# A change to a kernel

A Trainium2 kernel in raw Bass. Each change is traced through the code before it is run; then its result is given, and at the end why.

## The inputs

From the reference program:

~~~python
kernel_name = 'mk_vit_tower_cls_d1_tok_img256_3d28b0'
~~~

The reference program's inputs, by name, type and shape:

~~~text
x: float32 [2, 64, 64, 256]
cls_tok: float32 [1, 1, 256]
L0_tok_qkv_w: float32 [768, 256]
L0_tok_qkv_b: float32 [768]
L0_tok_proj_w: float32 [256, 256]
L0_tok_proj_b: float32 [256]
L0_attn_ke_w1: float32 [256, 256]
L0_attn_ke_b1: float32 [256]
L0_attn_ke_w2: float32 [256, 16]
L0_attn_ke_b2: float32 [16]
L0_attn_qe_w1: float32 [256, 256]
L0_attn_qe_b1: float32 [256]
L0_attn_qe_w2: float32 [256, 16]
L0_attn_qe_b2: float32 [16]
L0_attn_v_w: float32 [256, 256]
L0_attn_v_b: float32 [256]
L0_attn_out_ln_g: float32 [256]
L0_attn_out_ln_b: float32 [256]
L0_attn_out_w: float32 [256, 256]
L0_attn_out_b: float32 [256]
L0_attn_set_weights: float32 [4]
L0_attn_pos_weight: float32 []
L0_attn_gate_w1: float32 [256, 128]
L0_attn_gate_b1: float32 [128]
L0_attn_gate_w2: float32 [128, 1]
L0_attn_gate_b2: float32 [1]
L0_attn_lke_w1: float32 [256, 256]
L0_attn_lke_b1: float32 [256]
L0_attn_lke_w2: float32 [256, 16]
L0_attn_lke_b2: float32 [16]
L0_attn_surprise_scale: float32 []
L0_attn_surprise_bias: float32 []
L0_attn_resonance_scale: float32 []
L0_attn_resonance_threshold: float32 []
L0_attn_ltm_weight: float32 []
L0_attn_pos_freqs: float32 [16]
L0_attn_ltm_binding_mem: complex64 [16, 256]
L0_attn_ltm_count: float32 []
L0_ffn_attention_mask: float32 [8, 1, 1, 4096]
L0_ffn_wr: float32 [256, 1]
L0_ffn_br: float32 [1]
L0_ffn_w1: float32 [256, 1024]
L0_ffn_b1: float32 [1024]
L0_ffn_w2: float32 [1024, 256]
L0_ffn_b2: float32 [256]
~~~

## The kernel

This version passes the check below. Parts that the changes do not touch are left out, as marked.

~~~python
from contextlib import ExitStack
import numpy as np
import concourse.bass as bass
from concourse import mybir
ALU = mybir.AluOpType
ACT = mybir.ActivationFunctionType
AX_X = mybir.AxisListType.X
F32 = mybir.dt.float32
F32R = mybir.dt.float32r
BF16 = mybir.dt.bfloat16
I32 = mybir.dt.int32
P = 128
B, IMG, DIM = 2, 64, 256
KC = DIM // P
WIN, HEADS = 8, 8
HD = DIM // HEADS
WTOK = WIN * WIN
NPAIR = B * IMG * IMG // P
UNIT = 4
NUNIT = NPAIR // UNIT
UTOK = UNIT * P
TPB = IMG * IMG // P
# ... lines 23 to 26 left out
C_ID, C_TRI, C_STRICT, C_ONES = 0, P, 2 * P, 3 * P
# ... lines 28 to 39 left out
C_LOW = C_HIGH + COLS
C_BASE = C_LOW + COLS
NPLACE = C_BASE + B * PACK
def after(eng, sem, value):
    if not isinstance(value, int) or value > 0:
        eng.wait_ge(sem, value)
HI, LO = 0, 1
def high(ap):
    return ap.bitcast(F32)
def parts(f):
    return f(HI), f(LO)
def product(nc, out, lhs, rhs, start, stop):
    nc.tensor.matmul(out, lhs[HI], rhs[HI], start=start, stop=False)
    nc.tensor.matmul(out, lhs[HI], rhs[LO], start=False, stop=False)
    return nc.tensor.matmul(out, lhs[LO], rhs[HI], start=False, stop=stop)
def tokenizer(nc, g, a):
    with ExitStack() as ctx:
        sb = lambda name, shape, dt=F32: ctx.enter_context(nc.sbuf_tensor(name, shape, dt))
        sem = lambda name: ctx.enter_context(nc.semaphore(name))
        spare = g["V"]
        at = [0]
        def early(n, m):
            at[0] += n * m
            return spare[:, at[0] - n * m:at[0]].rearrange("p (k n) -> p k n", n=m)
        wqkv = early(KC, 3 * DIM)
        enc_w = [early(n, m) for n, m in ((KC, NHID * P), (KC, DIM), (NHID, NCOL))]
        wqkv_hl = sb("wqkv_hl", [P, 2, KC, 3 * DIM], F32R)
        wproj = sb("wproj", [P, KC, DIM])
        x_t, enc_hl = a["x_t"], (g["enc_w1"], g["enc_wv"], g["enc_w2"])
        xt = early(UNIT, KC * P).rearrange("p j (k n) -> p j k n", k=KC)
        xt_hl = sb("xt_hl", [P, 2, 2, KC, P], F32R)
        rope_c, rope_s, qk_rot = (early(1, 2 * DIM)[:, 0] for _ in range(3))
        q_t = sb("q_t", [P, KC, P])
        k_blk = early(KC, 8 * WTOK).rearrange("p k (w h n) -> p k w h n", w=2, h=4)
        v_half = early(UNIT, 2 * P).rearrange("p j (w n) -> p j w n", w=2)
        probs = sb("probs", [P, HEADS, WTOK])
        smax = sb("smax", [P, HEADS])
        ssum = sb("ssum", [P, HEADS])
        sinv = sb("sinv", [P, HEADS])
        p_t = sb("p_t", [P, 4, 2, WTOK])
        o_t = early(KC, UTOK)
        enc_loaded, enc_high = sem("enc_loaded"), sem("enc_high")
        w_loaded, w_high, w_split, x_high, x_split = sem("w_loaded"), sem("w_high"), sem("w_split"), sem("x_high"), sem("x_split")
        x_loaded = [sem(f"x_loaded{j}") for j in range(UNIT)]
        qk_ready, v_ready, tq_ready, sc_ready = sem("qk_ready"), sem("v_ready"), sem("tq_ready"), sem("sc_ready")
        pt_ready, av_ready, proj_ready = sem("pt_ready"), sem("av_ready"), sem("proj_ready")
        rope_done, rope_added, v_copied, qt_copied = sem("rope_done"), sem("rope_added"), sem("v_copied"), sem("qt_copied")
        kblk_done, max_done, sub_done, exp_done, sum_done = sem("kblk_done"), sem("max_done"), sem("sub_done"), sem("exp_done"), sem("sum_done")
        inv_done = sem("inv_done")
        p_ready, pt_copied, out0_copied, out1_copied = sem("p_ready"), sem("pt_copied"), sem("out0_copied"), sem("out1_copied")
        h_copied = sem("h_copied")
        ps_qk, ps_v, ps_tq, ps_sc, ps_pt, ps_av0, ps_av1, ps_proj = g["bank"]
        const, h, raw = g["const"], g["h"], g["raw"]
        ident = const[:, C_ID:C_ID + P]
        cos = const[:, C_COS:C_COS + HD]
        sin = const[:, C_SIN:C_SIN + HD]
        ones3, bias3 = g["ones3"], g["bias3"]
        LAST = NPAIR
        def live(s, lag):
            return not isinstance(s, int) or 0 <= s - lag < LAST
        def steps(eng, step):
            for s in range(2 * UNIT):
                step(s, s % UNIT, s // UNIT)
            with eng.Fori(2, NUNIT) as u:
                for j in range(UNIT):
                    step(u * UNIT + j, j, u)
            for s in range(LAST, LAST + 4):
                step(s, s % UNIT, NUNIT)
        def split_steps(eng, step):
            for s in range(UNIT):
                step(s, s, 0)
            with eng.Fori(1, NUNIT - 1) as u:
                for j in range(UNIT):
                    step(u * UNIT + j, j, u)
            for s in range(LAST - UNIT, LAST + 4):
                step(s, s % UNIT, s // UNIT)
        def next_x(s, j, u, split):
            if not isinstance(s, int) or s + 1 < LAST:
                split(s + 1, (j + 1) % UNIT, u + (j + 1) // UNIT)
        def o_rows(q, c, pair):
# ... lines 120 to 127 stand in the diff
                sp.dma_start(wqkv[:, :, :], a["qkv_w"].rearrange("(k p) n -> p k n", p=P)).then_inc(w_loaded, 16)
                sp.dma_start(wproj[:, :, :], a["proj_w"].rearrange("(k p) n -> p k n", p=P)).then_inc(w_loaded, 16)
                for j in range(UNIT):
                    sp.dma_start(xt[:, j, :, :], x_t[:, 0:1, j * P:(j + 1) * P]
                                 .rearrange("(k p) a n -> p k (a n)", p=P)).then_inc(x_loaded[j], 16)
                for w, name in zip(enc_w, ("enc_w1", "enc_wv", "enc_w2")):
                    sp.dma_start(w[:, :, :], a[name].rearrange("(k p) n -> p k n", p=P)).then_inc(enc_loaded, 16)
                with sp.Fori(1, NUNIT) as u:
                    for j in range(UNIT):
                        sp.wait_ge(x_split, u * UNIT + j - 3)
                        sp.dma_start(xt[:, j, :, :], x_t[:, bass.ds(u, 1), j * P:(j + 1) * P]
                                     .rearrange("(k p) a n -> p k (a n)", p=P)).then_inc(x_loaded[j], 16)
            @block.tensor
            def _(pe):
                pe.wait_ge(w_loaded, 32)
                pe.wait_ge(w_split, 1)
                def project(u, half):
                    if half:
                        pe.wait_ge(h_copied, (u - 1) * 2 + half)
                    for i in range(2):
                        po, tile = ps_proj[:, i * DIM:(i + 1) * DIM], 2 * half + i
                        for k in range(KC):
                            nc.tensor.matmul(po, o_t[:, k, tile * P:(tile + 1) * P], wproj[:, k, :], start=(k == 0), stop=False)
                        t = nc.tensor.matmul(po, ones3[:, :], bias3[:, 3 * DIM:4 * DIM], start=False, stop=True)
                    t.then_inc(proj_ready, 1)
                def step(s, j, u):
                    if live(s, 1):
                        pe.wait_ge(rope_added, s)
                        after(pe, kblk_done, s - 1)
                        for c in range(4):
                            t = nc.tensor.transpose(ps_tq[:, c * P:(c + 1) * P], qk_rot[:, c * P:(c + 1) * P], ident)
                        t.then_inc(tq_ready, 1)
                    if live(s, 0):
                        pe.wait_ge(x_split, s + 1)
                        after(pe, rope_done, s)
                        for k in range(KC):
# ... lines 164 to 184 stand in the diff
                        after(pe, sub_done, s - 1)
                        for w in range(2):
                            for c in range(KC):
                                t = nc.tensor.matmul(ps_sc[w * WTOK:(w + 1) * WTOK, :].rearrange("p (t c n) -> p t c n", t=4, c=KC)[:, :, c, :],
# ... lines 189 to 213 stand in the diff
                    if live(s, 1):
                        dve.wait_ge(tq_ready, s)
                        dve.wait_ge(qt_copied, s)
                        after(dve, sc_ready, s - 1)
                        for c in range(KC):
                            kt = ps_tq[:, (2 + c) * P:(3 + c) * P].rearrange("p (w n) -> p w n", w=2)
                            mask = const[:, C_HEAD:C_HEAD + 4]
                            t = nc.vector.tensor_tensor(k_blk[:, c, :, :, :], kt.unsqueeze(2).to_broadcast([P, 2, 4, WTOK]),
                                                        mask.unsqueeze(1).unsqueeze(3).to_broadcast([P, 2, 4, WTOK]), ALU.mult)
                        t.then_inc(kblk_done, 1)
                    if live(s, 0):
                        dve.wait_ge(qk_ready, s + 1)
                        after(dve, rope_added, s)
                        z = ps_qk[:, :].rearrange("p (a n) -> p a n", n=HD)
                        nc.vector.tensor_tensor(rope_c.rearrange("p (a n) -> p a n", n=HD), z,
                                                cos.unsqueeze(1).to_broadcast([P, 2 * HEADS, HD]), ALU.mult)
                        rs = rope_s.rearrange("p (a n) -> p a n", n=HD)
                        for e in range(2):
# ... lines 232 to 237 stand in the diff
                        nc.vector.tensor_reduce(smax[:, :], sc, AX_X, ALU.max).then_inc(max_done, 1)
                        dve.wait_ge(max_done, s)
# ... lines 240 to 255 stand in the diff
                        nc.vector.tensor_reduce(ssum[:, :], probs[:, :, :], AX_X, ALU.add).then_inc(sum_done, 1)
                        dve.wait_ge(sum_done, s)
# ... lines 258 to 263 stand in the diff
            @block.gpsimd
            def _(pool):
                def low_x(s, j, u):
                    pool.wait_ge(x_high, s + 1)
                    nc.gpsimd.tensor_tensor(xt_hl[:, j % 2, LO], xt[:, j], high(xt_hl[:, j % 2, HI]), ALU.subtract).then_inc(x_split, 1)
                def step(s, j, u):
                    next_x(s, j, u, low_x)
                    if live(s, 0):
                        pool.wait_ge(rope_done, s + 1)
                        after(pool, tq_ready, s)
                        nc.gpsimd.tensor_tensor(qk_rot, rope_c, rope_s, ALU.add).then_inc(rope_added, 1)
                    if live(s, 1):
                        pool.wait_ge(inv_done, s)
                        nc.gpsimd.tensor_tensor(probs[:, :, :], probs[:, :, :], sinv[:, :].unsqueeze(2).to_broadcast([P, HEADS, WTOK]),
                                                ALU.mult).then_inc(p_ready, 1)
                low_x(0, 0, 0)
                split_steps(pool, step)
                for i in range(len(enc_w)):
                    pool.wait_ge(enc_high, i + 1)
                    nc.gpsimd.tensor_tensor(enc_hl[i][:, LO], enc_w[i][:, :, :], high(enc_hl[i][:, HI]), ALU.subtract)
            @block.scalar
            def _(act):
                act.wait_ge(w_loaded, 32)
                nc.scalar.activation(wqkv_hl[:, HI], wqkv[:, :, :], ACT.Copy).then_inc(w_high, 1)
                def move_h(u, half):
                    act.wait_ge(proj_ready, (u - 1) * 2 + half + 1)
                    nc.scalar.activation(h[:, bass.ds(((u - 1) * 2 + half) * 2 * DIM, 2 * DIM)], ps_proj[:, :], ACT.Copy).then_inc(h_copied, 1)
                def high_x(s, j, u):
                    act.wait_ge(x_loaded[j], u * 16 + 16)
                    after(act, v_ready, s - 1)
                    nc.scalar.activation(xt_hl[:, j % 2, HI], xt[:, j], ACT.Copy).then_inc(x_high, 1)
                def step(s, j, u):
                    next_x(s, j, u, high_x)
                    if live(s, 1):
# ... lines 298 to 303 stand in the diff
                        for c in range(KC):
                            for w in range(2):
# ... lines 306 to 313 stand in the diff
                        nc.scalar.activation(p_t[:, :, :, :], ps_pt[:, :].rearrange("p (c w n) -> p c w n", c=4, w=2), ACT.Copy).then_inc(pt_copied, 1)
# ... lines 315 to 329 stand in the diff
                            nc.scalar.activation(part[:, HI], w, ACT.Copy).then_inc(enc_high, 1)
                high_x(0, 0, 0)
                split_steps(act, step)
NHID = 7
PLANES, SETS = 16, 4
JOINT = PLANES // SETS
NPH = 2 * (JOINT + PLANES) + PLANES
COL_K, COL_Q, COL_L, COL_G = 0, JOINT + PLANES, 2 * (JOINT + PLANES), NPH
NCOL = NPH + 1
KF = 2 * (JOINT + PLANES)
PF = 2 * PLANES
LT = P - PF
MAGIC = 1.5 * 2.0 ** 23
PI = float(np.float32(np.pi))
def normaliser(nc, g, block_name):
    with ExitStack() as ctx:
        sb = lambda name, shape, dt=F32: ctx.enter_context(nc.sbuf_tensor(name + block_name, shape, dt))
        sem = lambda name: ctx.enter_context(nc.semaphore(name + block_name))
        raw, mean, rstd = g["raw"], g["mean"], g["rstd"]
        view = raw[:, :].rearrange("p (t f) -> p t f", f=6)
        dif, var = sb("dif", [P, NT]), sb("var", [P, NT])
        step_done, var_ready, std_ready = sem("ln_step_done"), sem("var_ready"), sem("std_ready")
        with nc.Block() as block:
            @block.vector
            def _(dve):
                nc.vector.tensor_tensor(mean[:, :], view[:, :, 1], view[:, :, 4], ALU.add)
                nc.vector.tensor_tensor(dif[:, :], view[:, :, 1], view[:, :, 4], ALU.subtract)
                nc.vector.tensor_tensor(var[:, :], view[:, :, 2], view[:, :, 5], ALU.add).then_inc(step_done, 1)
                dve.wait_ge(step_done, 1)
                nc.vector.tensor_scalar(mean[:, :], mean[:, :], 0.5, None, ALU.mult)
                nc.vector.tensor_tensor(dif[:, :], dif[:, :], dif[:, :], ALU.mult)
                nc.vector.tensor_scalar(var[:, :], var[:, :], 1.0 / DIM, EPS, ALU.mult, ALU.add).then_inc(step_done, 1)
                dve.wait_ge(step_done, 2)
                nc.vector.scalar_tensor_tensor(out=var[:, :], in0=dif[:, :], scalar=0.25, in1=var[:, :],
                                               op0=ALU.mult, op1=ALU.add).then_inc(var_ready, 1)
                dve.wait_ge(std_ready, 1)
                nc.vector.reciprocal(rstd[:, :], var[:, :])
            @block.scalar
            def _(act):
                act.wait_ge(var_ready, 1)
                nc.scalar.activation(var[:, :], var[:, :], ACT.Sqrt).then_inc(std_ready, 1)
def encoders(nc, g, a):
    with ExitStack() as ctx:
        sb = lambda name, shape, dt=F32: ctx.enter_context(nc.sbuf_tensor(name, shape, dt))
        sem = lambda name: ctx.enter_context(nc.semaphore(name))
        EU, RING, BUF = 2, 4, 3
        SPLIT = NHID - 1
        UNITS, ETOK = NPAIR // EU, EU * P
        w1, wv, w2 = g["enc_w1"], g["enc_wv"], g["enc_w2"]
        b1 = sb("enc_b1", [P, NHID])
        b2 = sb("enc_b2", [NCOL, 2])
        xn = sb("xn", [P, EU, DIM])
        xn_t = sb("xn_t", [P, 2, KC, ETOK], F32R)
        hid = sb("hid", [P, BUF, ETOK])
        hid_hl = sb("hid_hl", [P, 2, SPLIT, ETOK], F32R)
        ph_t = sb("ph_t", [P, ETOK])
        b_loaded, b2_ready = sem("enc_b_loaded"), sem("b2_ready")
        xn_ready, xt_ready, xt_high, xt_split = sem("xn_ready"), sem("xt_ready"), sem("xt_high"), sem("xt_split")
        hid_ready, gelu_done, hid_high, hid_split = sem("hid_ready"), sem("gelu_done"), sem("hid_high"), sem("hid_split")
        v_ready, v_copied = sem("ev_ready"), sem("ev_copied")
        l2_begun = sem("l2_begun")
        l2_ready, tanh_done, pht_ready, ph_copied = sem("l2_ready"), sem("tanh_done"), sem("pht_ready"), sem("ph_copied")
        ps_t, ps_v, ps_l2, ps_ph = g["bank"][0:4]
        ring = g["bank"][4:8]
        h, V, th, mean, rstd, ident = g["h"], g["V"], g["th"], g["mean"], g["rstd"], g["const"][:, C_ID:C_ID + P]
        ones3, bias3 = g["ones3"], g["bias3"]
        is_cls = lambda u: isinstance(u, int) and u == UNITS
        first = lambda u: isinstance(u, int) and u == 0
        tiles = lambda u: 1 if is_cls(u) else EU
        def tokens(u, ap):
            return ap[:, :].rearrange("p (k n) -> p k n", k=KC)[:, :, 0:tiles(u) * P]
        def order(eng, unit):
            unit(0)
            with eng.Fori(1, UNITS - 1) as u:
                unit(u)
            unit(UNITS - 1)
            unit(UNITS)
        with nc.Block() as block:
            @block.sync
            def _(sp):
                for dst, src in ((b1[:, :], a["enc_b1"]), (b2[:, :], a["enc_b2"])):
                    sp.dma_start(dst, src).then_inc(b_loaded, 16)
            @block.vector
            def _(dve):
# ... lines 414 to 436 left out
                def unit(u):
# ... lines 438 to 452 left out
                    nc.vector.tensor_copy(V[:, bass.ds(u * EU * DIM, n)], ps_v[:, 0:n]).then_inc(v_copied, 1)
# ... lines 454 to 456 left out
            def _(act):
                def high_xt(u):
# ... lines 459 to 461 left out
                    nc.scalar.activation(xn_t[:, HI, :, 0:n], tokens(u, ps_t), ACT.Copy).then_inc(xt_high, 1)
                def high_hid(u, c):
# ... lines 464 to 467 left out
                    nc.scalar.activation(hid_hl[:, HI, c % SPLIT, 0:n], hid[:, c % BUF, 0:n], ACT.Copy).then_inc(hid_high, 1)
# ... lines 469 to 495 left out
            def _(pe):
                def turn(u):
                    pe.wait_ge(xn_ready, u + 1)
                    after(pe, xt_split, u)
                    for k in range(KC):
                        for i in range(tiles(u)):
                            t = nc.tensor.transpose(ps_t[:, (k * EU + i) * P:(k * EU + i + 1) * P], xn[:, i, k * P:(k + 1) * P], ident)
                    t.then_inc(xt_ready, 1)
                def turn_phases(u):
                    pe.wait_ge(tanh_done, u + 1)
                    after(pe, ph_copied, u)
                    for i in range(tiles(u)):
                        t = nc.tensor.transpose(ps_ph[:, i * P:(i + 1) * P], ph_t[:, i * P:(i + 1) * P], ident)
                    t.then_inc(pht_ready, 1)
                def unit(u):
# ... lines 511 to 530 left out
                    after(pe, v_copied, u)
# ... lines 532 to 550 left out
def prologue(nc, g, a):
    with ExitStack() as ctx:
        sb = lambda name, shape, dt=F32: ctx.enter_context(nc.sbuf_tensor(name, shape, dt))
        sem = lambda name: ctx.enter_context(nc.semaphore(name))
# ... lines 555 to 660 left out
def phasors(nc, g):
    with ExitStack() as ctx:
        sb = lambda name, shape, dt=F32: ctx.enter_context(nc.sbuf_tensor(name, shape, dt))
        sem = lambda name: ctx.enter_context(nc.semaphore(name))
# ... lines 665 to 677 left out
        with nc.Block() as block:
            @block.vector
            def _(dve):
# ... lines 681 to 689 left out
                for q, c in enumerate((COL_K, COL_Q)):
# ... lines 691 to 696 left out
                for q, c in enumerate((COL_K, COL_Q)):
# ... lines 698 to 708 left out
                half = 2 * JOINT * TPB
                for b in range(B):
                    n = V.tensor_tensor_scan(tot[:, b * half:(b + 1) * half], const[:, C_SEG:C_SEG + half],
                                             ps_tot[:, b * half:(b + 1) * half], 0.0, ALU.mult, ALU.add)
# ... lines 713 to 743 left out
            def _(act):
# ... lines 745 to 749 left out
                nc.scalar.activation(g["jcls"][:, :].rearrange("p (c f) -> p c f", c=2), trig[:, CLS, :, 0:JOINT], ACT.Copy).then_inc(trig_ready, 1)
# ... lines 751 to 757 left out
            def _(pe):
                pe.wait_ge(trig_ready, 2)
                for b in range(B):
                    for c in range(2):
                        keys = trig[:, b * TPB:(b + 1) * TPB, c, COL_K:COL_K + JOINT].rearrange("p t f -> p f t")
                        at = (b * 2 + c) * JOINT * TPB
                        for dst, col in ((ps_pre, C_STRICT), (ps_tot, C_ONES)):
                            n = nc.tensor.matmul(dst[:, at:at + JOINT * TPB], const[:, col:col + P], keys, start=True, stop=True)
                n.then_inc(sums_ready, 1)
def retrieval(nc, g, a):
    with ExitStack() as ctx:
        sb = lambda name, shape, dt=F32: ctx.enter_context(nc.sbuf_tensor(name, shape, dt))
        sem = lambda name: ctx.enter_context(nc.semaphore(name))
        kq, st, post, trig, V, h, raw = g["kq"], g["st"], g["post"], g["trig"], g["V"], g["h"], g["raw"]
        wg, gg, sc, const, wout, ones3, bias3 = g["wg"], g["gg"], g["sc"], g["const"], g["wout"], g["ones3"], g["bias3"]
        ident = const[:, C_ID:C_ID + P]
# ... lines 774 to 800 left out
        def live(s, lag, n):
            return not isinstance(s, int) or 0 <= s - lag < n
        def two_before(no, t):
            return no if isinstance(t, int) and t == 0 else no - 1
        with nc.Block() as block:
# ... lines 806 to 818 left out
            def _(pool):
                def wide(column):
                    return column.unsqueeze(2).to_broadcast([P, 2, KF // 2])
                def step(n0, t0, s, n, b, q):
                    if live(s, 0, n):
# ... lines 824 to 826 left out
                        if isinstance(s, int) and s == 0:
# ... lines 828 to 830 left out
                        elif not (isinstance(s, int) and s < 3):
# ... lines 832 to 843 left out
            def _(pe):
                def step(n0, t0, s, n, b, q):
                    m = q % 2
                    if live(s, 0, n):
# ... lines 848 to 850 left out
                        nc.tensor.transpose(ps_kq[:, 0:P], kq[:, q, 0, :], ident)
                        nc.tensor.transpose(ps_kq[:, P:2 * P], kq[:, q, 1, :], ident).then_inc(kqt_ready, 1)
                    if b is not None and isinstance(s, int) and s == 2:
# ... lines 854 to 857 left out
                    if live(s, 2, n):
# ... lines 859 to 870 left out
                    if live(s, 1, n):
# ... lines 872 to 875 left out
                    if live(s, 3, n):
# ... lines 877 to 879 left out
                        for k in range(KC):
                            x = nc.tensor.transpose(ps_yt[:, k * P:(k + 1) * P], y[:, 1 - m, k * P:(k + 1) * P], ident)
                        x.then_inc(yt_ready, 1)
                    if live(s, 4, n):
# ... lines 884 to 891 left out
            def _(act):
                def step(n0, t0, s, n, b, q):
                    m = q % 2
                    if b is not None and isinstance(s, int) and s == 2:
                        act.wait_ge(state_ready, b * STATES + 1)
                        nc.scalar.activation(st[0:LT, 0, :], ps_state[0:LT, 0:DIM], ACT.Copy).then_inc(state_copied, 1)
                    if live(s, 0, n):
# ... lines 899 to 901 left out
                        nc.scalar.activation(kq_t[:, m, :, :], ps_kq[:, 0:2 * P].rearrange("p (c n) -> p c n", c=2), ACT.Copy).then_inc(kqt_copied, 1)
                    if live(s, 2, n):
                        no, t = n0 + s - 2, s - 2
                        if b is not None:
                            act.wait_ge(state_ready, b * STATES + t + 2)
                            nc.scalar.activation(st[0:LT, 1 - m, :], ps_state[0:LT, 0:DIM], ACT.Copy).then_inc(state_copied, 1)
# ... lines 908 to 910 left out
                    if live(s, 3, n):
# ... lines 912 to 914 left out
                        nc.scalar.activation(y_t[:, 1 - m, :, :], ps_yt[:, 0:DIM].rearrange("p (k n) -> p k n", k=KC), ACT.Copy).then_inc(yt_copied, 1)
                order(act, step)
            @block.vector
            def _(dve):
# ... lines 919 to 928 left out
                def step(n0, t0, s, n, b, q):
                    behind = live(s, 4, n) and not (isinstance(s, int) and s == 4)
# ... lines 931 to 935 left out
                    def normalise():
                        if live(s, 3, n):
# ... lines 938 to 942 left out
                    if live(s, 1, n):
                        normalise()
                    if live(s, 2, n):
# ... lines 946 to 950 left out
                    if live(s, 1, n):
# ... lines 952 to 954 left out
                        mask = ident if b is None else const[:, C_TRI:C_TRI + P]
# ... lines 956 to 960 left out
                    if live(s, 2, n):
# ... lines 962 to 964 left out
                    if live(s, 4, n):
# ... lines 966 to 969 left out
                    if live(s, 2, n):
# ... lines 971 to 973 left out
                    if live(s, 4, n):
# ... lines 975 to 977 left out
                        if isinstance(s, int) and s == n + 3:
# ... lines 979 to 986 left out
def router(nc, g, a, out):
    with ExitStack() as ctx:
        sb = lambda name, shape, dt=F32: ctx.enter_context(nc.sbuf_tensor(name, shape, dt))
        sem = lambda name: ctx.enter_context(nc.semaphore(name))
# ... lines 991 to 1018 left out
        with nc.Block() as block:
            @block.sync
            def _(sp):
# ... lines 1022 to 1034 left out
                sp.wait_ge(base_ready, NUNIT + 1)
                for b in range(B):
                    sp.dma_start(rows[b * SEQ:b * SEQ + 1, :], h[0:1, CLS * DIM:NT * DIM]).then_inc(base_stored, 16)
            def two_at_a_time(eng, unit):
                unit(0, 0)
                unit(1, 1)
                with eng.Fori(1, NUNIT // 2) as r:
                    unit(r * 2, 0)
                    unit(r * 2 + 1, 1)
                unit(NUNIT, 0)
            @block.scalar
            def _(act):
                act.wait_ge(w_loaded, 3 * 16)
                for name in ("ffn_w1", "ffn_w2"):
                    nc.scalar.activation(g[name + "_hl"][:, HI], g[name][:, :, :], ACT.Copy).then_inc(w_high, 1)
                def normalise(u, m):
                    after(act, base_ready, u - 1)
                    for i in range(1 if isinstance(u, int) and u == NUNIT else UNIT):
# ... lines 1053 to 1059 left out
            def _(pool):
                for i, name in enumerate(("ffn_w1", "ffn_w2")):
                    pool.wait_ge(w_high, i + 1)
                    nc.gpsimd.tensor_tensor(g[name + "_hl"][:, LO], g[name][:, :, :], high(g[name + "_hl"][:, HI]), ALU.subtract)
                def add(u, m):
                    n = 1 if isinstance(u, int) and u == NUNIT else UNIT
# ... lines 1066 to 1071 left out
            def _(dve):
# ... lines 1073 to 1143 left out
                for b in range(B):
                    for e, c in enumerate((C_HIGH, C_LOW)):
# ... lines 1146 to 1175 left out
def feed_forward(nc, g, a, out):
    with ExitStack() as ctx:
        sb = lambda name, shape, dt=F32: ctx.enter_context(nc.sbuf_tensor(name, shape, dt))
        sem = lambda name: ctx.enter_context(nc.semaphore(name))
# ... lines 1180 to 1198 left out
        idx, ident = g["idx"], g["const"][:, C_ID:C_ID + P]
# ... lines 1200 to 1202 left out
        first = lambda u: isinstance(u, int) and u == 0
        exists = lambda u: not isinstance(u, int) or u < UNITS
# ... lines 1205 to 1212 left out
        def dmas(u, m):
            return 16 * UNIT * ((u - m) // 2) if isinstance(u, int) else (u - m) * (16 * UNIT // 2)
        with nc.Block() as block:
# ... lines 1216 to 1250 left out
            def _(dve):
# ... lines 1252 to 1279 left out
                def low_xt(u):
                    dve.wait_ge(xt_high, u + 1)
                    for k, src in enumerate((ps_t0, ps_t1)):
# ... lines 1283 to 1317 left out
            def _(act):
# ... lines 1319 to 1321 left out
                def high_xt(u):
                    act.wait_ge(xt_ready, u + 1)
                    after(act, hid_ready, u * FC)
                    for k, src in enumerate((ps_t0, ps_t1)):
                        t = nc.scalar.activation(xn_t[:, HI, k, :], src[:, :], ACT.Copy)
                    t.then_inc(xt_high, 1)
                def high_hid(u, c):
                    act.wait_ge(gelu_done, u * FC + c + 1)
                    nc.scalar.activation(hid_hl[:, HI, c, :], hid[:, c % RING, :], ACT.Copy).then_inc(hid_high, 1)
# ... lines 1331 to 1352 left out
            def _(pe):
                def turn(u):
                    pe.wait_ge(xn_ready, u + 1)
                    after(pe, xt_split, u)
                    for k, dst in enumerate((ps_t0, ps_t1)):
                        for i in range(UNIT):
                            t = nc.tensor.transpose(dst[:, i * P:(i + 1) * P], xn[:, i, k * P:(k + 1) * P], ident)
# ... lines 1360 to 1385 left out
def constants():
# ... lines 1387 to 1392 left out
    half = HD // 2
    inv_freq = (1.0 / 10000.0 ** (np.arange(0, half, 2, dtype=np.float32) / half)).astype(np.float32)
    row, col = (p % WTOK) // WIN, p % WIN
# ... lines 1396 to 1464 left out
def kernel(**inputs):
# ... lines 1466 to 1481 left out
    arrays = {
# ... lines 1483 to 1485 left out
        "x_t": i["x"].reshape(B, IMG // w, w, IMG // w, w, DIM).transpose(5, 0, 1, 3, 2, 4).reshape(DIM, NUNIT, UTOK),
# ... lines 1487 to 1514 left out
~~~

## The check

Each version is built for the chip and then run in the instruction-level simulator with its race detector on. The run must end, and the outputs must be finite and agree with the reference within bounds. A version can fail by a data race, a semaphore race, a deadlock, NaN or inf, wrong values, a read of memory that it has not written, or a refusal by the build. The simulator fills memory that was never written with NaN and refuses most reads of bytes that still belong to an earlier tile. The race detector takes semaphore waits and drains, with what follows from them, as order. Queue order serves between TensorE's matmuls and transposes, except in the row-tile case below; on another engine it does not order a compute instruction's write after an earlier compute instruction's read, whatever the distance. It also counts as data races, when nothing orders them, two engines on one PSUM bank and 32-partition quadrant, reads included; two matmuls from different row tiles of one tiling mode into one bank and quadrant; and two Pool instructions in which different Q7 cores both read or both write the same 16 partitions, the cores being counted from each operand's start partition. A wait on an engine's compute instruction covers its earlier compute instructions. Most reads of SBUF or PSUM bytes last written under another tensor's name are refused, padding included.

## Change 1, to the kernel above

~~~diff
--- before.py
+++ after.py
@@ -120,8 +120,8 @@
             return o_t[q * HD:(q + 1) * HD, c, :].rearrange("p (r w n) -> p w r n", r=WIN, w=WIN)[:, 2 * pair:2 * pair + 2]
         def o_head(ps, q):
             return ps[q * HD:(q + 1) * HD, :].rearrange("p (w h r n) -> p w h r n", w=2, h=4, r=WIN)[:, :, q]
-        def unit_done(s, j):
-            return j == 2 and (not isinstance(s, int) or s >= UNIT)
+        def unit_done(s, j, half):
+            return j == 2 + half and (not isinstance(s, int) or s >= UNIT)
         with nc.Block() as block:
             @block.sync
             def _(sp):
@@ -164,21 +164,25 @@
                             product(nc, ps_qk[:, :], parts(lambda c: xt_hl[:, j % 2, c, k, :]),
                                     parts(lambda c: wqkv_hl[:, c, k, 0:2 * DIM]), k == 0, False)
                         nc.tensor.matmul(ps_qk[:, :], ones3[:, :], bias3[:, 0:2 * DIM], start=False, stop=True).then_inc(qk_ready, 1)
+                    if unit_done(s, j, 1):
+                        project(u, 1)
+                    if live(s, 3):
+                        pe.wait_ge(pt_copied, s - 2)
+                        pe.wait_ge(v_copied, s - 2)
+                        after(pe, out0_copied, s - 3)
+                        after(pe, out1_copied, s - 3)
+                        for c, dst in enumerate((ps_av0, ps_av1)):
+                            for w in range(2):
+                                t = nc.tensor.matmul(dst[:, w * 256:(w + 1) * 256],
+                                                     v_half[c * WTOK:(c + 1) * WTOK, (j - 3) % UNIT, w, :],
+                                                     p_t[c * WTOK:(c + 1) * WTOK, :, w, :], start=True, stop=True)
+                        t.then_inc(av_ready, 1)
+                    if live(s, 0):
                         after(pe, v_copied, s)
                         for k in range(KC):
                             product(nc, ps_v[:, 0:DIM], parts(lambda c: xt_hl[:, j % 2, c, k, :]),
                                     parts(lambda c: wqkv_hl[:, c, k, 2 * DIM:3 * DIM]), k == 0, False)
                         nc.tensor.matmul(ps_v[:, 0:DIM], ones3[:, :], bias3[:, 2 * DIM:3 * DIM], start=False, stop=True).then_inc(v_ready, 1)
-                    if unit_done(s, j):
-                        pe.wait_ge(out0_copied, (u - 1) * UNIT + UNIT)
-                        pe.wait_ge(out1_copied, (u - 1) * UNIT + UNIT)
-                        project(u, 0)
-                    if live(s, 2):
-                        pe.wait_ge(p_ready, s - 1)
-                        after(pe, pt_copied, s - 2)
-                        for c in range(4):
-                            t = nc.tensor.transpose(ps_pt[:, c * P:(c + 1) * P], probs[:, 2 * c:2 * c + 2, :], ident)
-                        t.then_inc(pt_ready, 1)
                     if live(s, 1):
                         pe.wait_ge(qt_copied, s)
                         pe.wait_ge(kblk_done, s)
@@ -189,25 +193,22 @@
                                                      q_t[:, c, w * WTOK:(w + 1) * WTOK],
                                                      k_blk[:, c, w, :, :], start=True, stop=True)
                         t.then_inc(sc_ready, 1)
-                    if unit_done(s, j):
-                        project(u, 1)
                     if live(s, 2):
-                        pe.wait_ge(pt_copied, s - 1)
-                        pe.wait_ge(v_copied, s - 1)
-                        after(pe, out0_copied, s - 2)
-                        after(pe, out1_copied, s - 2)
-                        for c, dst in enumerate((ps_av0, ps_av1)):
-                            for w in range(2):
-                                t = nc.tensor.matmul(dst[:, w * 256:(w + 1) * 256],
-                                                     v_half[c * WTOK:(c + 1) * WTOK, (j - 2) % UNIT, w, :],
-                                                     p_t[c * WTOK:(c + 1) * WTOK, :, w, :], start=True, stop=True)
-                        t.then_inc(av_ready, 1)
+                        pe.wait_ge(p_ready, s - 1)
+                        after(pe, pt_copied, s - 2)
+                        for c in range(4):
+                            t = nc.tensor.transpose(ps_pt[:, c * P:(c + 1) * P], probs[:, 2 * c:2 * c + 2, :], ident)
+                        t.then_inc(pt_ready, 1)
+                    if unit_done(s, j, 0):
+                        pe.wait_ge(out0_copied, (u - 1) * UNIT + UNIT)
+                        pe.wait_ge(out1_copied, (u - 1) * UNIT + UNIT)
+                        project(u, 0)
                 steps(pe, step)
             @block.vector
             def _(dve):
                 dve.wait_ge(w_high, 1)
                 nc.vector.tensor_tensor(wqkv_hl[:, LO], wqkv[:, :, :], high(wqkv_hl[:, HI]), ALU.subtract).then_inc(w_split, 1)
-                BEHIND = 2 * UNIT - 1
+                BEHIND = 2 * UNIT
                 def statistics(t):
                     nc.vector.bn_stats(raw[:, bass.ds(t * 6, 6)], h[:, bass.ds(t * DIM, DIM)])
                 def step(s, j, u):
@@ -232,6 +233,13 @@
                             t = nc.vector.tensor_tensor(rs[:, :, e::2], z[:, :, 1 - e::2],
                                                         sin[:, e::2].unsqueeze(1).to_broadcast([P, 2 * HEADS, HD // 2]), ALU.mult)
                         t.then_inc(rope_done, 1)
+                    if live(s, 3):
+                        dve.wait_ge(av_ready, s - 2)
+                        for q in range(4):
+                            t = nc.vector.tensor_copy(
+                                o_rows(q, 0, (j - 3) % UNIT),
+                                o_head(ps_av0, q))
+                        t.then_inc(out0_copied, 1)
                     if live(s, 1):
                         dve.wait_ge(sc_ready, s)
                         sc = ps_sc[:, :].rearrange("p (h n) -> p h n", h=HEADS)
@@ -240,16 +248,9 @@
                         after(dve, pt_ready, s - 1)
                         nc.vector.tensor_tensor(probs[:, :, :], sc, smax[:, :].unsqueeze(2).to_broadcast([P, HEADS, WTOK]),
                                                 ALU.subtract).then_inc(sub_done, 1)
-                    if live(s, 2):
-                        dve.wait_ge(av_ready, s - 1)
-                        for q in range(4):
-                            t = nc.vector.tensor_copy(
-                                o_rows(q, 0, (j - 2) % UNIT),
-                                o_head(ps_av0, q))
-                        t.then_inc(out0_copied, 1)
                     if not isinstance(s, int) or s >= BEHIND:
                         if j == BEHIND % UNIT:
-                            dve.wait_ge(h_copied, u * 2)
+                            dve.wait_ge(h_copied, (u - 1) * 2)
                         statistics(s - BEHIND)
                     if live(s, 1):
                         dve.wait_ge(exp_done, s)
@@ -258,6 +259,7 @@
                         after(dve, p_ready, s - 1)
                         nc.vector.reciprocal(sinv[:, :], ssum[:, :]).then_inc(inv_done, 1)
                 steps(dve, step)
+                dve.wait_ge(h_copied, 2 * NUNIT)
                 for t in range(LAST + 4 - BEHIND, LAST):
                     statistics(t)
                 nc.vector.bn_stats(raw[:, CLS * 6:NT * 6], h[:, CLS * DIM:NT * DIM])
@@ -298,6 +300,15 @@
                         act.wait_ge(tq_ready, s)
                         after(act, sc_ready, s - 1)
                         nc.scalar.activation(q_t[:, :, :], ps_tq[:, 0:2 * P].rearrange("p (k n) -> p k n", k=KC), ACT.Copy).then_inc(qt_copied, 1)
+                    if unit_done(s, j, 1):
+                        move_h(u, 1)
+                    if live(s, 3):
+                        act.wait_ge(av_ready, s - 2)
+                        for q in range(4):
+                            t = nc.scalar.activation(
+                                o_rows(q, 1, (j - 3) % UNIT),
+                                o_head(ps_av1, q), ACT.Copy)
+                        t.then_inc(out1_copied, 1)
                     if live(s, 0):
                         act.wait_ge(v_ready, s + 1)
                         after(act, av_ready, s - 3)
@@ -306,8 +317,6 @@
                                 t = nc.scalar.activation(v_half[c * WTOK:(c + 1) * WTOK, j, w, :],
                                                          ps_v[w * WTOK:(w + 1) * WTOK, c * P:(c + 1) * P], ACT.Copy)
                         t.then_inc(v_copied, 1)
-                    if unit_done(s, j):
-                        move_h(u, 0)
                     if live(s, 2):
                         act.wait_ge(pt_ready, s - 1)
                         after(act, av_ready, s - 2)
@@ -315,15 +324,8 @@
                     if live(s, 1):
                         act.wait_ge(sub_done, s)
                         nc.scalar.activation(probs[:, :, :], probs[:, :, :], ACT.Exp, scale=SCALE).then_inc(exp_done, 1)
-                    if unit_done(s, j):
-                        move_h(u, 1)
-                    if live(s, 2):
-                        act.wait_ge(av_ready, s - 1)
-                        for q in range(4):
-                            t = nc.scalar.activation(
-                                o_rows(q, 1, (j - 2) % UNIT),
-                                o_head(ps_av1, q), ACT.Copy)
-                        t.then_inc(out1_copied, 1)
+                    if unit_done(s, j, 0):
+                        move_h(u, 0)
                     if isinstance(s, int) and s == UNIT - 1:
                         act.wait_ge(enc_loaded, len(enc_w) * 16)
                         for part, w in zip(enc_hl, enc_w):
~~~

### Trace

1. The hunks in diff order.
- `unit_done` gains `half`: half 0 at j == 2, half 1 at j == 3.
- PE: the order within a step becomes tq, qk, `project(u, 1)`, av for pair s-3, v, sc, pt, `project(u, 0)`. Banks are `ps_av0/1`, `ps_v`, `ps_sc`, `ps_pt`, `ps_proj`. Semaphores include `pt_copied`, `v_copied`, `out0/1_copied`, `av_ready`, `p_ready`, `h_copied`, `proj_ready`.
- DVE: `BEHIND` goes from 7 to 8. The `out0` copy moves to lag 3, after rope and before the scores. The statistics wait becomes `(u - 1) * 2`, and a tail wait `2 * NUNIT` is added.
- ACT: `move_h(u, 1)` and `out1` (lag 3) go before the v copy. `move_h(u, 0)` goes after exp.

2. Constants: NPAIR = 2·64·64/128 = 64, UNIT 4, NUNIT 16, LAST 64. `steps` runs s = 0..7, then u = 2..15 (s = 8..63), then 64..67 with u = 16. `split_steps` runs 0..3, then u = 1..14 (s = 4..59), then 60..67 with u = s // 4. A symbolic s makes `live` true; its smallest value is 4 on ACT and 8 on PE and DVE, both above lag 3. At lag 3, pair 63 falls at s = 66, within the four extra steps.

3. Does av read the right slots? At s = 3, PE waits `pt_copied` ≥ 1 and `v_copied` ≥ 1 and reads `v_half` slot (3-3)%4 = 0. At s = 10 (j = 2) the pair is 7, slot (2-3)%4 = 3, waits at 8. At s = 66, pair 63, slot 3, waits at 64. The counts match pair + 1.

4. Is a `v_half` slot overwritten early now that av is a step later? ACT at step s writes slot s%4, last holding pair s-4, whose av runs in PE step s-1 and raises `av_ready` to s-3. The kept line `after(act, av_ready, s - 3)` asks exactly that, and the moved `out1` block has already waited for s-2. Four slots suffice.

5. Is the single `p_t` safe? ACT at step s writes pair s-2 over pair s-3. `after(act, av_ready, s - 2)` means pairs through s-3 have been multiplied. Of `pt_copied`, av of pair s-3 needs only s-2, raised in ACT step s-1. `ps_pt` is rewritten for pair s-2 after `pt_copied` s-2, so pair s-3 has been read out.

6. `ps_av0` and `ps_av1`: PE writes pair s-3 after `out0_copied` and `out1_copied` reach s-3, meaning pairs through s-4 have been evacuated. DVE reads only `ps_av0` and ACT only `ps_av1`, each after `av_ready` s-2, so no bank is shared at one time. The two row tiles (c = 0, 1) still go to separate banks, which is what the Trainium skill asks of different row tiles.

7. Can `o_t` be overwritten while project still reads it? `o_rows` spreads a pair over all eight row groups, so every tile of `o_t` needs all four pairs. Unit 0: av of pair 3 runs at s = 6, and `project(1, 0)` at the end of that step waits for both copies at 4. `project(1, 1)` is in step 7 before av of pair 4, whose output is the next to enter `o_t`. DVE and ACT write it only after `av_ready` ≥ 5, and that wait covers the earlier project matmuls. Both halves therefore read unit 0's data.

8. `ps_proj`: half 1 waits `h_copied` ≥ (u-1)*2+1, raised by `move_h(u, 0)` at the end of ACT step 6. Half 0 has no `h_copied` wait: does `project(2, 0)` at s = 10 overwrite a bank that `move_h(1, 1)` still reads? It waits `out1_copied` ≥ 8, raised in ACT step 10. `move_h(1, 1)` stands in ACT step 7 ahead of that step's `out1`, so the wait covers it.

9. `probs`: sub at step s writes pair s-1 after `pt_ready` ≥ s-1, so the transpose of pair s-2 has read it. That transpose now follows sc in the PE step. Does the cycle sc → sub → pt → sc arise? PE sc at s waits `sub_done` s-1 from DVE step s-1. PE pt at s waits `p_ready` s-1 from the Pool's step s-1, fed by `inv_done` s-1. DVE sub at s then takes `sc_ready` s and `pt_ready` s-1, both earlier. No cycle.
The reuse of `smax` and `ssum` on DVE stays ordered: `sc_ready` s follows `sub_done` s-1, and `pt_ready` s-1 follows `inv_done` s-1 through the Pool.

10. `ps_v` and `xt_hl`: v matmuls come later in the step, still after `v_copied` ≥ s. `high_x` for token pair s+1 waits `v_ready` ≥ s, so pair s-1 has left both its qk and v matmuls before its buffer is rewritten. Unchanged in meaning.

11. Deadlock around one unit end. PE step 6: qk; av of pair 3 needs ACT step 5's `pt_copied`; v; sc needs `qt_copied` 6 (ACT step 6, early) and `kblk_done` 6; pt needs `p_ready` 5; project 0 needs DVE and ACT step 6 copies, which need only av. ACT step 6 then passes v, pt, exp (`sub_done` 6) and `move_h(1, 0)`. None of these needs PE step 7.
PE step 7: `rope_added` 7 comes from Pool step 6 after DVE rope of step 6. Pool first waits `x_high` 8 from the start of ACT step 6. Then `project(1, 1)` needs `h_copied` 1. ACT step 7 does q_t, then `move_h(1, 1)`. DVE step 7's `av_ready` 5 follows. The chain always points back.

12. Statistics: the first is s = 8, j = 0 = 8 % 4, with wait (2-1)*2 = 2, both halves of unit 0, for t = 0..3. At u = 9 the wait is 16, units 0..7, t = 28..31. At u = 16 the wait is 30, units 0..14, t = 56..59. The tail waits 32 and covers range(68-8, 64) = 60..63. Tile t belongs to unit t // 4, so none is read before `move_h`. DVE's wait at s = 8 rests on ACT step 7, which needs no DVE work past step 7.

13. The end: s = 66 runs av 63 (`pt_copied` 64 from ACT step 65), then `project(16, 0)` at copies ≥ 15*4+4 = 64. At s = 67 j = 3, `project(16, 1)` waits `h_copied` ≥ 31 and ACT moves the last half, giving 32. At s = 3, j = 3, the guard `s >= UNIT` keeps half 1 from running early. PE, ACT and DVE agree on every count.

14. Operand legality: the moved matmuls, copies and activations keep their shapes, banks and partition starts; no tensor or semaphore is new. Each semaphore that the change touches is still raised only by compute instructions of its one incrementing engine, so a semaphore race has no new source.

15. The riskiest new access is the DVE and ACT write of the next unit's first pair into `o_t` at j = 3, while half 1 of the projection is fresh. `project(u, 1)` stands before av in the PE step, and `av_ready` ≥ s-2 closes it. With every lag, tail and wait agreeing, the forecast is a pass.

Verdict before the run: it passes the check (chance of passing: 94 in 100).

### Result

The version passed the check.

## Why change 1 passed

A near version read memory that it had not written, or went out of bounds:

~~~text
RuntimeError: Attempt to read data for sbuf tensor h (id: 7) accessed memory that's uninitialized
~~~

From that version to this one:

~~~diff
--- before.py
+++ after.py
@@ -260,4 +260,5 @@
                         nc.vector.reciprocal(sinv[:, :], ssum[:, :]).then_inc(inv_done, 1)
                 steps(dve, step)
+                dve.wait_ge(h_copied, 2 * NUNIT)
                 for t in range(LAST + 4 - BEHIND, LAST):
                     statistics(t)
~~~

The easiest place to break is the end of the statistics loop. With `BEHIND = 2 * UNIT`, the guard `j == BEHIND % UNIT` is j = 0. The last in-loop wait, `dve.wait_ge(h_copied, (u - 1) * 2)`, comes at s = 64 with u = 16: value 30, units 0 to 14, tiles 56 to 59. The tail `range(LAST + 4 - BEHIND, LAST)` is 60 to 63, the last unit, which `move_h(16, 0)` and `move_h(16, 1)` write only in ACT steps 66 and 67. DVE's last loop waits do not cover those moves.

The line that orders it is `dve.wait_ge(h_copied, 2 * NUNIT)`, value 32. The near version differs only by lacking it, and its run read uninitialized bytes of `h`. The message names no instruction; likely the read was a tail `statistics(t)` ahead of the last moves.

In the kernel before the change, `BEHIND` was 7, so the guard fell at j = 3. At s = 67 the wait `u * 2` was 32, which covered tile 60 and the tail 61 to 63.

The rule comes from the code and the message: DVE must be ordered after the last write it consumes, here by a wait on that write's semaphore. On a chip the missing wait would let stale `h` into the statistics (not run).

The trace in hindsight. Step 12 decided it: it recounted the in-loop waits to 30 and gave the tail `range(68-8, 64)` its own wait of 32. Step 15 named the `o_t` write at j = 3 as riskiest, closed by `av_ready`; the near run shows that the tail read of `h` also hung on one line, which step 12 had already closed. The pass settles, for the checker, the lag-3 slot counts of steps 3 to 6, the projection hand-over of steps 7 and 8, and the deadlock question of steps 9 and 11.

To carry over. When a change to a pipeline's lag moves the step at which a consumer waits, recount the last in-loop wait against the epilogue's range, because the old wait may have covered the final unit and the new one may not.
